# A change to a kernel

A Trainium2 kernel in raw Bass. Each change is traced through the code before it is run; then its result is given, and at the end why.

## The inputs

From the reference program:

~~~python
kernel_name = 'mk_vit_tower_postln_d2_tok_img768_r4_5e2490'
~~~

The reference program's inputs, by name, type and shape:

~~~text
x: float32 [16, 3, 96, 96]
L0_tok_conv_w: float32 [192, 3, 16, 16]
L0_tok_conv_b: float32 [192]
L0_tok_pos_table: float32 [1024, 192]
L0_attn_w_qkv: float32 [192, 576]
L0_attn_b_qkv: float32 [576]
L0_attn_w_proj: float32 [192, 192]
L0_attn_b_proj: float32 [192]
L0_ffn_ln1_g: float32 [192]
L0_ffn_ln1_b: float32 [192]
L0_ffn_in_w: float32 [576, 192]
L0_ffn_in_b: float32 [576]
L0_ffn_out_w: float32 [192, 192]
L0_ffn_out_b: float32 [192]
L0_ffn_mlp_w1: float32 [192, 768]
L0_ffn_mlp_b1: float32 [768]
L0_ffn_mlp_w2: float32 [768, 192]
L0_ffn_mlp_b2: float32 [192]
L0_ffn_ln2_g: float32 [192]
L0_ffn_ln2_b: float32 [192]
L0_ffn_gate_w: float32 [4, 192]
L0_ffn_gate_b: float32 [4]
L0_ffn_exp_w1: float32 [4, 192, 768]
L0_ffn_exp_b1: float32 [4, 768]
L0_ffn_exp_w2: float32 [4, 768, 192]
L0_ffn_exp_b2: float32 [4, 192]
L1_attn_Wq: float32 [192, 192]
L1_attn_bq: float32 [192]
L1_attn_Wk: float32 [192, 192]
L1_attn_bk: float32 [192]
L1_attn_Wv: float32 [192, 192]
L1_attn_bv: float32 [192]
L1_ffn_gumbel_weights: float32 [3]
L1_ffn_n1l_g: float32 [192]
L1_ffn_n1l_b: float32 [192]
L1_ffn_n1s_g: float32 [192]
L1_ffn_n1s_b: float32 [192]
L1_ffn_w_qkv: float32 [192, 576]
L1_ffn_w_proj: float32 [192, 192]
L1_ffn_b_proj: float32 [192]
L1_ffn_n2l_g: float32 [192]
L1_ffn_n2l_b: float32 [192]
L1_ffn_n2s_g: float32 [192]
L1_ffn_n2s_b: float32 [192]
L1_ffn_w_fc1: float32 [192, 768]
L1_ffn_b_fc1: float32 [768]
L1_ffn_w_fc2: float32 [768, 192]
L1_ffn_b_fc2: float32 [192]
~~~

## The kernel

This version passes the check below. Parts that the changes do not touch are left out, as marked.

~~~python
import numpy as np
import concourse.bass as bass
from concourse import mybir
from contextlib import ExitStack
F32 = mybir.dt.float32
F32R = mybir.dt.float32r
ALU = mybir.AluOpType
ACT = mybir.ActivationFunctionType
AX = mybir.AxisListType
IMAGES, IN_CH, SIDE_PX, PATCH = 16, 3, 96, 16
GRID = SIDE_PX // PATCH
SEQ = GRID * GRID
TOKENS = IMAGES * SEQ
DIM, HEADS, HIDDEN, EXPERTS = 192, 12, 768, 4
HEAD = DIM // HEADS
PATCH_K = IN_CH * PATCH * PATCH // 128
HALF = DIM // 2
TILE = 96
TILES = TOKENS // TILE
BLOCK = TOKENS // 2
BTILES = TILES // 2
HK = HIDDEN // 128
PAIRS = IMAGES // 2
BPAIRS = PAIRS // 2
PAIR = 2 * SEQ
SECOND = 64
ROWS = SECOND + SEQ
GROUP = 3
GROUPS = HEADS // GROUP
# ... lines 30 to 43 stand in the diff
GATE_AT = len(BROWS) * DIM
GUM_AT = GATE_AT + EXPERTS
# ... lines 46 to 52 stand in the diff
NCONST = GE_AT + EXPERTS * EXPERTS
MHA = {0: 0, 1: 1, 3: 2}
ROUNDS = ["M", "E0", "E1", "E2", "E3", "F"]
X_OF = {0: 0, 1: 1, 2: 4, 3: 5}
NORM_OF = {0: "a", 2: "c", 3: "n2"}
NORM_BEHIND = {("M", 0): "ln2", ("M", 1): "ln2", ("E3", 0): "b", ("E3", 1): "b", ("F", 0): "d", ("V2", 1): "d"}
def _front(a, b):
    return [("x", X_OF[a], b), ("k", a, b), ("q", a, b), ("vt", a, b)]
def _attend(a, b, before, norm, split, then):
    s, e, t, w = [[(n, a, b, i) for i in range(BPAIRS)] for n in "SETW"]
    v = [("v", a, b, j) for j in range(2)]
# ... lines 64 to 75 stand in the diff
    return [("h", rnd, b, i) for i in range(HK // 2)]
# ... lines 77 to 86 stand in the diff
    h = _hidden("E0", 0)
    o += [h[0], ("s", "M", 1), ("n", "ln2", 1), h[1], h[2], ("x", 3, 1), ("s", "E0", 0), ("gate", 1), ("ws", 2, 1)]
    h = _hidden("E0", 1)
    o += h[0:2] + [("comb",), h[2], ("ws", 3, 0)]
    for e in range(1, EXPERTS):
# ... lines 92 to 103 left out
        if e + 3 < len(ROUNDS):
            o += [("ws", e + 3, 0)]
    o += [("k", 2, 0), ("q", 2, 0), ("table", "exp"), ("s2", 0), ("e2", 0), ("s", "E3", 1), ("t2", 0), ("z2", 0),
          ("n", "b", 1), ("x", 4, 1), ("p", 2, 0), ("k", 2, 1), ("q", 2, 1), ("n", "c", 0), ("x", 5, 0), ("s2", 1), ("e2", 1)]
# ... lines 108 to 114 stand in the diff
    with_statistics = []
    for p in o:
        with_statistics.append(p)
        if p[0] == "p" and p[1] in NORM_OF:
# ... lines 119 to 126 left out
def _vector_order():
    o = list(ORDER)
    def move(piece, behind):
        o.remove(piece)
        o.insert(o.index(behind) + 1, piece)
    move(("h", "M", 0, 2), ("p", 1, 1))
    move(("h", "F", 0, 2), ("p", 3, 1))
    move(("s", "F", 0), ("h", "V1", 1, 2))
    move(("st", "d", 0), ("s", "F", 0))
    move(("n", "d", 0), ("h", "V2", 1, 2))
    move(("s", "E0", 0), ("comb",))
    move(("h", "M", 0, 0), ("W", 1, 1, 3))
    move(("h", "F", 0, 0), ("W", 3, 1, 3))
    move(("h", "E3", 1, 1), ("x", 4, 0))
# ... lines 141 to 146 stand in the diff
def _scalar_order():
    o = list(ORDER)
    h = ("h", "M", 0, 0)
    o.remove(h)
    o.insert(o.index(("T", 1, 1, 3)) + 1, h)
    o.insert(o.index(("T", 1, 1, 2)) + 1, ("table", "gelu"))
    return o
# ... lines 154 to 161 stand in the diff
}
def _emptying(piece):
# ... lines 164 to 170 stand in the diff
    if kind == "v":
        return GROUP
    return 1 if kind in ("c", "p", "gate", "ct", "cb", "s2", "t2", "z2") else None
GAINS = {1: (("ln1_g", "ln1_b"),) * 2, 3: (("ln2_g", "ln2_b"),) * 2,
# ... lines 175 to 187 left out
NORM_NO, NORMED_FIRST, NORMED = {}, {}, {}
# ... lines 189 to 195 left out
WIDTH = {"V1": KEEP[1], "V2": KEEP[2]}
# ... lines 197 to 207 left out
def tower(nc, x, conv_w, pos, qkv0, proj0, inw, outw, mw1, mw2, ew1, ew2, eb2, gw, qkv2, qkv3, proj3,
          fw1, fw2, cols, hcols, brows, const, out):
    ctx = ExitStack()
    with ctx:
        def sb(name, shape, dt=F32):
            return ctx.enter_context(nc.sbuf_tensor(name, shape, dt))
        def sem(name):
            return ctx.enter_context(nc.semaphore(name))
# ... lines 216 to 228 left out
        const_sb = sb("const_sb", [128, NCONST])
        ident = const_sb[:, ID_AT:ID_AT + 128]
        vmask = const_sb[0:GK, VM_AT:VM_AT + GROUPS * GW].rearrange("p (g w) -> p g w", g=GROUPS)
        amask = const_sb[0:PAIR, AM_AT:AM_AT + PAIR]
        gum = brows_sb[:, GUM_AT:GUM_AT + 3]
        gsum = sb("gsum", [128, 3])
# ... lines 235 to 243 stand in the diff
        NRM = sb("NRM", [TILE, TILES, DIM])
        XT = sb("XT", [HALF, 2, TOKENS])
        XS = [sb(f"XT_{part}", [HALF, 2, TOKENS], F32R) for part in ("hi", "lo")]
        VT3 = sb("VT3", [HALF, 2, IMAGES // 2, GROUP * SEQ])
        QT = sb("QT", [HALF, 2, TOKENS])
        KT = sb("KT", [HALF, 2, TOKENS])
        OT = KT
# ... lines 251 to 262 left out
        P = sb("P", [ROWS, 2, HEADS, SEQ])
        PT = sb("PT", [GK, 2, GROUPS, ROWS])
        O = sb("O", [ROWS, BPAIRS, DIM])
        mx = sb("mx", [ROWS, 2, HEADS])
# ... lines 267 to 285 left out
        R = ctx.enter_context(nc.psum_tensor("R", [128, 4, BANK], F32))
# ... lines 287 to 291 left out
        def gbanks(turn, parts, n):
            return G[TURN[turn] % 2][0:parts, :, 0:n]
        def bt(b):
            return slice(b * BTILES, (b + 1) * BTILES)
        def bc(b):
            return slice(b * BLOCK, (b + 1) * BLOCK)
        def col(name, half):
            return cols_sb[:, COLS.index(name), half:half + 1]
        def row(name, parts, n):
            i = BROWS.index(name)
            return brows_sb[0:parts, i * DIM:(i + 1) * DIM].unsqueeze(1).broadcast_to([parts, n, DIM])
        LOADS = [f"x{t}" for t in range(BTILES + 1)] + ["conv_w0", "conv_w1", "pos", "brows", "const", "cols", "qkv0", "qkv1", "qkv2", "qkv3", "proj0",
                 "proj1", "proj3", "hcols", "gw", "eb2"]
        loaded = {n: sem("loaded_" + n) for n in LOADS}
# ... lines 306 to 317 stand in the diff
        turned = sem("probs_transposed")
        pt_ready = sem("pt_ready")
        mixed = sem("mixed")
        o_ready = sem("o_ready")
# ... lines 322 to 341 left out
        eff = sem("scaled_weights")
        dve_step = sem("dve_step")
        pool_step = sem("pool_step")
# ... lines 345 to 350 stand in the diff
                eng.wait_ge(xs_hi, 2 * (i + 1))
                if turn[1:] in BOTH_X:
# ... lines 353 to 358 stand in the diff
            return (2 * MHA[a] + b) * BPAIRS + t
        def wait_hid_free(eng, rnd, b):
            n = HIDDEN_NO["h", rnd, b, 0]
            before = [h for h in list(HIDDEN_NO)[:n] if HID_AT[h[1], h[2]] == HID_AT[rnd, b]]
            if before:
                eng.wait_ge(rfull, BTILES * (SECOND_NO["s", before[-1][1], before[-1][2]] + 1))
        def wait_slot_free(eng, r, i):
            if r >= 2 and i == 0:
                wait_full(eng, ("h", ROUNDS[r - 2], 1, HK // 2 - 1))
            elif r >= 2:
                eng.wait_ge(rfull, BTILES * (SECOND_NO["s", ROUNDS[r - 2], 1] + 1))
        block = ctx.enter_context(nc.Block())
        @block.sync
        def _(sp):
            def load(name, dst, src):
                sp.dma_start(dst, src).then_inc(loaded[name], 16)
            def load_raw(i, src):
# ... lines 376 to 378 left out
                sp.dma_start(raw[i % 2][:], src).then_inc(raw_loaded[i % 2], 16)
# ... lines 380 to 394 left out
            wait_full(sp, ("vt", 0, 1))
# ... lines 396 to 398 left out
            wait_full(sp, ("vt", 1, 1))
# ... lines 400 to 416 left out
        def _(pe):
            mm, tr = nc.tensor.matmul, nc.tensor.transpose
            def idle(piece, bank):
                for i in range(IDLE.get(piece, 0)):
                    mm(bank[:, 0:128], ident, ident, start=True, stop=True)
# ... lines 422 to 429 left out
            def patches(b):
                if b == 0:
                    pe.wait_ge(loaded["conv_w0"], 16)
                g = gslots(("c", b), TILE, BTILES)
                for t in range(BTILES):
                    if b == 0 or t == 0:
                        pe.wait_ge(loaded[f"x{b * BTILES + t}"], 16)
# ... lines 437 to 439 left out
                    for k in range(PATCH_K):
                        if b == 0 and t == 0 and k == PATCH_K // 2:
                            pe.wait_ge(loaded["conv_w1"], 16)
# ... lines 443 to 449 left out
            def tokens_to_channels(k, b):
                turn = ("x", k, b)
                src = {0: H, 1: NRM, 2: Y, 3: NRM, 4: H, 5: NRM, 6: NRM}[k]
                claim(turn)
                if k == 0:
                    pe.wait_ge(loaded["const"], 16)
# ... lines 456 to 459 left out
                for t in range(BTILES):
                    if k not in (0, 2):
                        first = NORMED_FIRST[{1: "a", 3: "ln2", 4: "b", 5: "c", 6: "n2"}[k], b]
                        pe.wait_ge(normed, first - BTILES + t + 1)
# ... lines 464 to 467 left out
            def project(n, a, b):
                claim((n, a, b))
                if n == "k":
                    wait_emptied(pe, ("x", X_OF[a], b))
                    if a == 2:
                        pe.wait_ge(loaded[f"qkv{a}"], 16)
                    else:
                        pe.wait_ge(xs_lo, SPLIT_X.index((X_OF[a], b)) + 1)
                        pe.wait_ge(qs_hi, SPLIT_A.index(a) + 1)
                        pe.wait_ge(qs_lo, SPLIT_A.index(a) + 1)
# ... lines 478 to 489 left out
            def project_out(a, b):
# ... lines 491 to 495 left out
                if a != 2:
                    pe.wait_ge(loaded[f"proj{a}"], 16)
# ... lines 498 to 505 left out
            def values_of(a, b, j):
                turn = ("v", a, b, j)
                claim(turn)
                wait_emptied(pe, ("vt", a, b))
                g = gslots(turn, GK, 4)
                for i in range(4):
                    for k in range(2):
                        last = tr(g[:, i, k * HALF:(k + 1) * HALF], VT3[:, k, 4 * j + i, :], ident[0:HALF, 0:HALF])
                last.then_inc(full, 1)
            def scores(a, b, t):
# ... lines 516 to 565 stand in the diff
                turn = ("O", a, b)
                claim(turn)
                pe.wait_ge(o_ready, pair_no(a, b, BPAIRS))
                g = gbanks(turn, HALF, BPAIRS * 2 * SECOND)
# ... lines 570 to 592 left out
            def second(rnd, b, last_tile=False):
# ... lines 594 to 607 left out
                src = hid[HID_AT[rnd, b]]
# ... lines 609 to 624 left out
            def gate(b):
                pe.wait_ge(loaded["gw"], 16)
# ... lines 627 to 721 left out
        def _(act):
            A = nc.scalar.activation
            act_steps = [0]
            def out_of(turn, ins):
                ins.then_inc(emptied[TURN[turn] % 2], 1)
            def channels(k, b):
                turn = ("x", k, b)
                if (k, b) not in SPLIT_X:
                    return
                wait_full(act, turn)
                g = gbanks(turn, HALF, BLOCK)
                whole, upper = XT[:, :, bc(b)], XS[0][:, :, bc(b)]
                if k in GAINS and (k, b) not in BOTH_X:
                    for a in range(2):
                        gain, shift = GAINS[k][b]
                        A(whole[:, a, :], g[:, a, :], ACT.Identity, bias=col(shift, a), scale=col(gain, a)).then_inc(act_step, 1)
                        act_steps[0] += 1
                    act.wait_ge(act_step, act_steps[0])
                    A(upper, whole, ACT.Copy).then_inc(xs_hi, 2)
                    return
                for a in range(2):
                    if (k, b) in BOTH_X:
                        gain, shift = GAINS[k][b]
                        if a == 1:
                            act.wait_ge(xs_sum, 2 * BOTH_X.index((k, b)) + 1)
                        A(upper[:, a, :], g[:, a, :], ACT.Identity, bias=col(shift, a), scale=col(gain, a)).then_inc(xs_hi, 1)
                    else:
                        A(upper[:, a, :], g[:, a, :], ACT.Copy).then_inc(xs_hi, 1)
            def value_channels(a, b):
# ... lines 751 to 755 left out
                for k in range(2):
                    out_of(turn, A(VT3[:, k, :, :].rearrange("p i (r m) -> p i r m", r=GROUP),
                                   gbanks(turn, HALF, BLOCK)[:, k, :].rearrange("p (i m) -> p i m", m=SEQ)
                                   .unsqueeze(2).broadcast_to([HALF, IMAGES // 2, GROUP, SEQ]), ACT.Copy))
# ... lines 760 to 765 stand in the diff
                    if a == 3:
                        out_of(turn, A(dst, g[:, i, :], ACT.Copy))
                    else:
                        out_of(turn, A(dst, g[:, i, :], ACT.Identity, bias=col(f"A{a}_b{n}", i)))
            def weights(a, b, t):
                n = pair_no(a, b, t)
                p = P[:, n % 2, :, :].rearrange("p h m -> p (h m)")
                scale = HEAD ** -0.5
                if a == 0:
# ... lines 775 to 781 stand in the diff
            def copy_transposed(a, b, t):
                n = pair_no(a, b, t)
# ... lines 784 to 790 stand in the diff
                wait_full(act, turn)
                src = gslots(turn, GK, 4).rearrange("p i (g c) -> p i g c", g=GROUPS)
                at = b * IMAGES // 2 + 4 * j
                for h in range(GROUP):
                    ch = slice(h * HEAD, (h + 1) * HEAD)
                    out_of(turn, A(V[:, at:at + 4, :, ch], src[:, :, :, ch], ACT.Identity, bias=0.0,
                                   scale=vmask[:, 0, h * HEAD:h * HEAD + 1]))
            def attention_out(a, b):
                turn = ("O", a, b)
                wait_full(act, turn)
                for k in range(2):
                    src = gbanks(turn, HALF, BPAIRS * 2 * SECOND)[:, k, :].rearrange("p (i r) -> p i r", r=SECOND)[:, :, 0:SEQ]
                    dst = OT[:, k, bc(b)].rearrange("p (i m) -> p i m", m=SEQ)
                    out_of(turn, A(dst, src, ACT.Copy) if a == 3 else
                           A(dst, src, ACT.Identity, bias=col(f"A{a}_bv", k)))
            def gelu(rnd, b, i):
# ... lines 807 to 809 left out
                if n == 0:
                    act.wait_ge(loaded["hcols"], 16)
# ... lines 812 to 814 left out
                bias = HCOLS.index("F" if rnd in WIDTH else rnd)
                for u in range(2):
                    out_of(turn, A(tmp[:, u, :], gbanks(turn, 128, BLOCK)[:, u, :], ACT.Gelu,
                                   bias=hcols_sb[:, bias, 2 * i + u:2 * i + u + 1]))
# ... lines 819 to 823 left out
                dst = hid[HID_AT[rnd, b]][0][:, 2 * i:2 * i + 2, :]
                if (rnd, b) in BRANCH:
                    j = BRANCH[rnd, b]
                    A(dst, tmp, ACT.Identity, bias=0.0, scale=gum[:, j:j + 1]).then_inc(hid_hi, 1)
                else:
                    A(dst, tmp, ACT.Copy).then_inc(hid_hi, 1)
            for i in range(2):
                ks = slice(i * PATCH_K // 2, (i + 1) * PATCH_K // 2)
                act.dma_start(conv_sb[:, ks, :], conv_w[:, ks, :]).then_inc(loaded[f"conv_w{i}"], 16)
            act.dma_start(pos_sb, pos).then_inc(loaded["pos"], 16)
            act.dma_start(const_sb[:], const).then_inc(loaded["const"], 16)
            act.dma_start(brows_sb[:], brows.partition_broadcast(128)).then_inc(loaded["brows"], 16)
            act.dma_start(cols_sb[:], cols).then_inc(loaded["cols"], 16)
            act.wait_ge(loaded["conv_w0"], 16)
            act.wait_ge(loaded["conv_w1"], 16)
            A(conv_parts[0], conv_sb, ACT.Copy).then_inc(conv_hi, 1)
            act.wait_ge(loaded[f"x{BTILES}"], 16)
            for t in range(BTILES):
                A(patch_parts[0][:, t, :, :], xp_sb[:, 1, t, :, :], ACT.Copy).then_inc(conv_hi, 1)
            act.wait_ge(loaded["cols"], 16)
            act.wait_ge(loaded["const"], 16)
            A(idle[:], const_sb[:, 0:1], ACT.Exp)
            act.wait_ge(loaded["brows"], 16)
            for kind, *at in SCALAR_ORDER:
# ... lines 848 to 865 left out
                elif kind == "comb":
                    act.wait_ge(logit_diff, 1)
                    A(LE[:], LX[:], ACT.Tanh).then_inc(logit_tanh, 1)
# ... lines 869 to 886 left out
        def _(dve):
            v = nc.vector
            steps = [0]
            def link(ins):
                ins.then_inc(dve_step, 1)
                steps[0] += 1
                dve.wait_ge(dve_step, steps[0])
# ... lines 894 to 897 left out
            def row_statistics(src, ts):
                for t in ts:
                    v.bn_stats(bst[:, t, :], src[:, t, :]).then_inc(dve_step, 1)
                    steps[0] += 1
            def deviations(norm, ts):
# ... lines 903 to 910 left out
                v.tensor_scalar(shifted_var[:, 0, at], var, EPS, None, ALU.add).then_inc(stats, 1)
# ... lines 912 to 923 left out
            def normalise_tiles(dst, src, i, ts):
                for t in ts:
                    v.tensor_scalar(dst[:, t, :], src[:, t, :], mv[:, t, 0:1], rs[:, i, t:t + 1],
                                    ALU.subtract, ALU.mult).then_inc(normed, 1)
            def normalise(norm, b, residual=False):
                src = RB if norm == "b" else Y
                if norm in ("a", "c"):
                    dst, i = (H, 0) if residual else (NRM, 1)
                else:
                    dst, i = (NRM if norm in ("ln2", "n2") else H), 0
                ts = range(b * BTILES, (b + 1) * BTILES)
                if (norm, b) == LAST_NORM:
                    dve.wait_ge(rstd, NORM_NO[norm, b] + 2)
                    ts = ts[2:]
                else:
                    dve.wait_ge(rstd, NORM_NO[norm, b] + 1)
                normalise_tiles(dst, src, i, ts)
            def patch_rows(b):
                if b == 0:
                    dve.wait_ge(loaded["pos"], 16)
                    dve.wait_ge(loaded["brows"], 16)
# ... lines 945 to 947 left out
            def lower_part(k, b):
# ... lines 949 to 958 left out
                if (k, b) in BOTH_X:
                    wait_full(dve, turn)
                    gain, shift = GAINS[k][b]
                    for a in (1, 0):
                        if a == 0:
                            dve.wait_ge(xs_hi, 2 * i + 1)
                        v.tensor_scalar(whole[:, a, :], g[:, a, :], col(gain, a), col(shift, a), ALU.mult,
                                        ALU.add).then_inc(xs_sum, 1)
# ... lines 967 to 969 left out
            def qkv_upper(a):
                dve.wait_ge(loaded[f"qkv{a}"], 16)
                if a == 1:
                    wait_full(dve, ("c", 1))
                elif a == 3:
                    dve.wait_ge(rfull, BTILES * (SECOND_NO["s", "E3", 0] + 1))
                v.tensor_copy(qkv_parts[a][0], qkv_sb[a][:]).then_inc(qs_hi, 1)
# ... lines 977 to 999 stand in the diff
                v.tensor_tensor(O[:, t, :].rearrange("p (g s d) -> p g s d", g=GROUPS, s=GROUP),
                                o[:, :, 0:GV].rearrange("p g (s d) -> p g s d", s=GROUP),
                                rden[:, n % 2, :, :].unsqueeze(3).broadcast_to([ROWS, GROUPS, GROUP, HEAD]),
                                ALU.mult).then_inc(o_ready, 1)
            def add_projection(a, b):
                turn = ("p", a, b)
                wait_full(dve, turn)
                wait_resid(f"A{a}", b)
                out_of(turn, v.tensor_tensor(Y[:, bt(b), :], gslots(turn, TILE, BTILES), RB[:, bt(b), :], ALU.add))
            def hidden_lower(rnd, b, i):
                n = HIDDEN_NO["h", rnd, b, i]
                tmp = hid_tmp[:, n % 2, :]
                if rnd in WIDTH:
                    wait_emptied(dve, ("h", rnd, b, i))
                    j = BRANCH[rnd, b]
                    v.tensor_scalar(hid[HID_AT[rnd, b]][0][:, 2 * i:2 * i + 2, :].rearrange("p u t -> p (u t)"), tmp,
                                    gum[:, j:j + 1], None, ALU.mult).then_inc(hid_hi, 1)
# ... lines 1017 to 1028 left out
            def second_sum(rnd, b):
                no = SECOND_NO["s", rnd, b]
                width = WIDTH.get(rnd, DIM)
                norm = NORM_BEHIND.get((rnd, b))
                for i in range(BTILES):
                    t = b * BTILES + i
                    if i == 2 and norm:
                        dve.wait_ge(rfree, BTILES * no + 2)
                        row_statistics(RB if norm == "b" else Y, range(t - 2, t))
                        if (norm, b) == LAST_NORM:
                            dve.wait_ge(dve_step, steps[0])
                            deviations(norm, range(t - 2, t))
                            dve.wait_ge(rstd, NORM_NO[norm, b] + 1)
# ... lines 1042 to 1046 left out
                    if rnd in ("M", "F"):
                        if i == 0:
                            wait_resid(rnd, b)
                        ins = v.tensor_tensor(Y[:, t, :], ps, RB[:, t, :], ALU.add)
                    elif rnd in WIDTH:
# ... lines 1052 to 1055 left out
                        ins = v.tensor_tensor(Y[:, t, 0:width], second_half, Y[:, t, 0:width], ALU.add)
                    else:
                        e = int(rnd[1])
                        if i == 0:
# ... lines 1060 to 1063 left out
                            if e == 1:
                                wait_emptied(dve, ("cb", b))
                        ins = v.scalar_tensor_tensor(out=RB[:, t, :], in0=ps, scalar=comb[:, t, e:e + 1],
                                                     in1=RB[:, t, :], op0=ALU.mult, op1=ALU.add)
                    ins.then_inc(rfree, 1)
# ... lines 1069 to 1075 left out
            def rank():
                wait_emptied(dve, ("gate", 0))
                wait_emptied(dve, ("gate", 1))
# ... lines 1079 to 1094 left out
            def combine_weights():
                dve.wait_ge(logit_tanh, 1)
                v.scalar_tensor_tensor(out=comb[:], in0=LE[:], scalar=1.0, in1=L[:], op0=ALU.add,
                                       op1=ALU.mult).then_inc(comb_ready, 1)
                dve.wait_ge(comb_ready, 1)
            def single_softmax(b):
# ... lines 1101 to 1109 left out
                                ALU.subtract).then_inc(single, 1)
                dve.wait_ge(single_exp, b + 1)
                link(v.tensor_reduce(st1[:, 1, pairs], p, AX.X, ALU.add))
                link(v.reciprocal(st1[:, 2, pairs], st1[:, 1, pairs]))
# ... lines 1114 to 1121 stand in the diff
                dve.wait_ge(conv_hi, t + 2)
                v.tensor_tensor(patch_parts[1][:, t, :, :], xp_sb[:, 1, t, :, :], patch_parts[0][:, t, :, :].bitcast(F32),
                                ALU.subtract).then_inc(conv_lo, 1)
            for kind, *at in VECTOR_ORDER:
                if kind == "c":
                    patch_rows(*at)
                elif kind == "x":
                    if tuple(at) in SPLIT_X:
                        lower_part(*at)
                    if at[0] == 4:
# ... lines 1132 to 1139 stand in the diff
                    weights(*at)
                elif kind == "W":
                    normalise_mixed(*at)
                elif kind == "p":
# ... lines 1144 to 1164 left out
                elif kind == "cb":
                    b = at[0]
                    dve.wait_ge(rfree, BTILES * (SECOND_NO["s", "E0", b] + 1))
                    wait_full(dve, ("cb", b))
                    out_of(("cb", b), v.tensor_tensor(RB[:, bt(b), :], gslots(("cb", b), TILE, BTILES), RB[:, bt(b), :], ALU.add))
# ... lines 1170 to 1172 left out
        def _(pool):
            g = nc.gpsimd
            steps = [0]
            def link(ins):
                ins.then_inc(pool_step, 1)
                steps[0] += 1
                pool.wait_ge(pool_step, steps[0])
            def residual(stage, b):
                def add(first, second):
# ... lines 1182 to 1184 left out
                if stage == "A0":
                    wait_emptied(pool, ("c", b))
                    ins = add(H, row("A0_bp", TILE, BTILES))
                elif stage == "A1":
                    pool.wait_ge(normed, NORMED["a", b])
                    ins = add(H, row("A1_bp", TILE, BTILES))
                elif stage == "M":
                    wait_emptied(pool, ("p", 1, b))
                    ins = add(Y, row("mlp_b2", TILE, BTILES))
                elif stage == "E":
                    pool.wait_ge(rfree, BTILES * (SECOND_NO["s", "M", b] + 1))
                    ins = add(Y, H[:, bt(b), :])
                elif stage == "A2":
                    pool.wait_ge(normed, NORMED["b", b])
                    ins = add(H, row("A2_bv", TILE, BTILES))
                elif stage == "A3":
                    pool.wait_ge(normed, NORMED["c", b])
                    ins = add(H, row("A3_bp", TILE, BTILES) if b == 0 else small(0))
                else:
                    wait_emptied(pool, ("p", 3, b))
# ... lines 1205 to 1216 stand in the diff
                for i, (lo, hi) in enumerate(parts):
                    at = slice(b * BTILES + lo, b * BTILES + hi)
                    pool.wait_ge(stats, NORM_NO[norm, b] + 1 + i)
                    g.tensor_tensor(rs[:, 0:n, at], shifted_var[:, 0:n, at], mhalf[:, 0:n, lo:hi], ALU.pow).then_inc(rstd, 1)
            def weight_lower(r, i):
                pool.wait_ge(ws_hi, SPLIT_NO["ws", r, i] + 1)
                hi, lo = w_parts[r % 2][i]
                g.tensor_tensor(lo, raw[i][:], hi.bitcast(F32), ALU.subtract).then_inc(ws_lo, 1)
            def set_ones():
                ones = vmask[:, :, GV:GW].unsqueeze(1).broadcast_to([GK, IMAGES, GROUPS, GROUP])
                g.tensor_copy(V[:, :, :, GV:GW], ones).then_inc(ones_set, 1)
            def branch_sums():
# ... lines 1229 to 1234 left out
                pool.wait_ge(loaded["proj3"], 16)
                w = proj_sb[3]
                for a, lo, hi, s in ((0, 0, c1, gcol[:, 0:1]), (0, c1, c2, gsum[0:HALF, 1:2]),
                                     (0, c2, DIM, gsum[0:HALF, 0:1]), (1, 0, DIM, gsum[0:HALF, 0:1])):
                    g.tensor_scalar(proj3s_sb[:, a, lo:hi], w[:, a, lo:hi], s, None, ALU.mult).then_inc(eff, 1)
# ... lines 1240 to 1245 left out
            pool.wait_ge(loaded["const"], 16)
            pool.wait_ge(loaded["brows"], 16)
            for piece in ORDER:
                kind, *at = piece
                if kind == "p" and at[0] in NORM_OF:
# ... lines 1251 to 1258 stand in the diff
                    i = SPLIT_A.index(at[0])
                    pool.wait_ge(qs_hi, i + 1)
                    hi, lo = qkv_parts[at[0]]
                    g.tensor_tensor(lo, qkv_sb[at[0]][:], hi.bitcast(F32), ALU.subtract).then_inc(qs_lo, 1)
                elif piece == ("z2", 1):
                    wait_full(pool, piece)
# ... lines 1265 to 1272 left out
HID_AT = {(r, b): b for r in ROUNDS for b in range(2)}
HID_AT["V1", 1], HID_AT["V2", 1] = 0, 1
BRANCH = {("F", 1): 0, ("V1", 1): 1, ("V2", 1): 2}
def _constants():
# ... lines 1277 to 1283 stand in the diff
            s = p // SEQ
            c[p, at + s * HEAD:at + (s + 1) * HEAD] = 1
            c[p, at + GV + s] = 1
    for p in range(PAIR):
        for m in range(PAIR):
            c[p, AM_AT + m] = 0 if p // SEQ == m // SEQ else -1e30
    for e in range(EXPERTS):
        for f in range(EXPERTS):
# ... lines 1292 to 1297 stand in the diff
    at = np.searchsorted(boundaries, frac, side="right")
    return (at[:, None] * side + at).reshape(-1)
def kernel(**inputs):
    import concourse.bacc as _bacc
    from concourse.bass_utils import run_bass_kernel_spmd as _run
# ... lines 1303 to 1308 stand in the diff
    x = x.reshape(PATCH_K, 128, 2, BTILES, TILE).transpose(1, 2, 3, 0, 4)
    conv = a["L0_tok_conv_w"].reshape(DIM, PATCH_K, 128).transpose(2, 1, 0)
# ... lines 1311 to 1318 stand in the diff
    hcols = hcols.reshape(len(HCOLS), HK, 128).transpose(2, 0, 1)
    brows = np.concatenate([a["L0_tok_conv_b"], a["L0_attn_b_proj"], a["L0_ffn_out_b"], a["L0_ffn_mlp_b2"],
# ... lines 1321 to 1334 stand in the diff
    nc = _bacc.Bacc("TRN2", target_bir_lowering=False, num_devices=1)
    arrays, args = {}, []
    for name, v in ins.items():
# ... lines 1338 to 1344 left out
~~~

## The check

Each version is built for the chip and then run in the instruction-level simulator with its race detector on. The run must end, and the outputs must be finite and agree with the reference within bounds. A version can fail by a data race, a semaphore race, a deadlock, NaN or inf, wrong values, a read of memory that it has not written, or a refusal by the build. The simulator fills memory that was never written with NaN and refuses most reads of bytes that still belong to an earlier tile.

## Change 1, to the kernel above

~~~diff
--- before.py
+++ after.py
@@ -30,14 +30,17 @@
 GK = GROUP * SEQ
 GV = GROUP * HEAD
 GW = GV + GROUP
-HHEADS = HEADS // 2
-POOL_FROM = 5
+STRIP = 32
+STRIPS = HALF // STRIP
+SHEADS = STRIP // HEAD
+SCOLS = 2 * SHEADS * SEQ
+TURNED_BANK = STRIPS
 EPS = 1e-5
 WARM = 4
 BANK = 512
 SLOT = 256
 KEEP = (DIM, DIM // 2, DIM // 3)
-COLS = ["A0_bq", "A0_bk", "A0_bv", "ln1_g", "ln1_b", "A1_bq", "A1_bk", "A1_bv", "ln2_g", "ln2_b",
+COLS = ["A0_bq", "A0_bk0", "A0_bk1", "A0_bv", "ln1_g", "ln1_b", "A1_bq", "A1_bk0", "A1_bk1", "A1_bv", "ln2_g", "ln2_b",
         "A2_bq", "A2_bk", "n1l_g", "n1l_b", "n1s_g", "n1s_b", "n2l_g", "n2l_b", "n2s_g", "n2s_b"]
 HCOLS = ["M", "E0", "E1", "E2", "E3", "F"]
 BROWS = ["conv_b", "A0_bp", "A1_bp", "mlp_b2", "A2_bv", "A3_bp", "fc2_b"]
@@ -46,7 +49,7 @@
 NROWS = GUM_AT + 3
 ID_AT = 0
 HM_AT = ID_AT + 128
-VM_AT = HM_AT + HHEADS
+VM_AT = HM_AT + SHEADS
 AM_AT = VM_AT + GROUPS * GW
 GT_AT = AM_AT + PAIR
 GE_AT = GT_AT + EXPERTS * EXPERTS
@@ -64,12 +67,14 @@
     out = [] if not before else [("z2", before[1])] if before[0] == 2 else [("O", *before)]
     o = [s[0]] + out + [e[0], s[1], e[1]] + ([("p", *before)] if before else [])
     if then[-1][0] == "h" and then[0] == ("x", 2, 0):
-        return o + [t[0], then[0], s[2], v[0], e[2], t[1], s[3], v[1], e[3], w[0], then[2], t[2], w[1]] + split + [
-            t[3], w[2], w[3], then[3]]
-    o += [t[0], s[2], v[0], e[2]] + norm + [t[1], s[3]]
+        return o + [t[0], then[0], s[2], v[0], e[2], w[0], s[3], e[3], t[1], then[2], w[1], v[1], t[2]] + split + [
+            then[3], w[2], t[3], w[3]]
+    o += [t[0], s[2], v[0], e[2]] + norm + [w[0], s[3]]
     if then[-1][0] == "h":
-        return o + [w[0], then[0], e[3], t[2], v[1], w[1]] + split + [t[3], ("table", "gelu"), w[2], then[2], w[3], then[3]]
-    return o + [w[0], then[0], e[3], t[2], w[1], v[1]] + _residual_norm(norm) + [then[1], t[3], then[2], w[2]] + split + [then[3], w[3]]
+        return o + [then[0], e[3], t[1], v[1], w[1], t[2]] + split + [then[2], w[2], t[3], ("table", "gelu"), w[3], then[3]]
+    return o + [then[0], e[3], t[1], v[1], w[1]] + _residual_norm(norm) + [then[1], t[2], then[2], w[2]] + split + [then[3], t[3], w[3]]
+def _joined(first, second):
+    return first[:-1] + [second[0], first[-1]] + second[1:]
 def _residual_norm(norm):
     return [("nh",) + n[1:] for n in norm if n[1] in ("a", "c")]
 def _hidden(rnd, b):
@@ -77,10 +82,10 @@
 def _order():
     o = [("qs", 0), ("c", 0), ("c", 1), ("x", 0, 0), ("x", 0, 1), ("k", 0, 0), ("q", 0, 0), ("vt", 0, 0)]
     o += _attend(0, 0, (), [], [("ws", 0, 0), ("qs", 1)], [("nop",)] + _front(0, 1)[1:])
-    o += _attend(0, 1, (0, 0), [("n", "a", 0)], [("ws", 0, 1)], _front(1, 0))
-    o += _attend(1, 0, (0, 1), [("n", "a", 1)], [("ws", 1, 0)], _front(1, 1))
+    o = _joined(o, _attend(0, 1, (0, 0), [("n", "a", 0)], [("ws", 0, 1)], _front(1, 0)))
+    o = _joined(o, _attend(1, 0, (0, 1), [("n", "a", 1)], [("ws", 1, 0)], _front(1, 1)))
     h = _hidden("M", 0)
-    o += _attend(1, 1, (1, 0), [], [("ws", 1, 1)], [("x", 2, 0), ("nop",)] + h[0:2])
+    o = _joined(o, _attend(1, 1, (1, 0), [], [("ws", 1, 1)], [("x", 2, 0), ("nop",)] + h[0:2]))
     o += [("O", 1, 1), h[2], ("p", 1, 1), ("x", 2, 1), ("s", "M", 0)]
     h = _hidden("M", 1)
     o += [("n", "ln2", 0), h[0], h[1], ("x", 3, 0), h[2], ("gate", 0), ("ws", 2, 0)]
@@ -108,7 +113,7 @@
     o += _front(3, 0)[1:2] + [("nh", "c", 0)] + _front(3, 0)[2:] + [("t2", 1)]
     o += _attend(3, 0, (2, 1), [("n", "c", 1)], [], _front(3, 1))
     h = _hidden("F", 0)
-    o += _attend(3, 1, (3, 0), [("n", "n2", 0)], [], [("x", 6, 0), ("nop",)] + h[0:2])
+    o = _joined(o, _attend(3, 1, (3, 0), [("n", "n2", 0)], [], [("x", 6, 0), ("nop",)] + h[0:2]))
     o += [("O", 3, 1), h[2], ("p", 3, 1), ("n", "n2", 1), ("s", "F", 0), ("x", 6, 1), ("last tile", "F", 0), ("n", "d", 0)]
     o += _hidden("F", 1) + _hidden("V1", 1) + [("s", "F", 1)] + _hidden("V2", 1) + [("s", "V1", 1), ("s", "V2", 1)]
     o += [("n", "d", 1)]
@@ -141,6 +146,8 @@
     for a in MHA:
         for b in range(2):
             move(("S", a, b, 3), ("W", a, b, 0))
+        move(("S", a, 1, 0), ("W", a, 0, 3))
+    move(("S", 1, 0, 0), ("W", 0, 1, 3))
     move(("S", 1, 0, 3), ("x", 1, 1))
     move(("S", 3, 0, 3), ("x", 5, 1))
     return o
@@ -154,8 +161,7 @@
 VECTOR_ORDER = _vector_order()
 SCALAR_ORDER = _scalar_order()
 IDLE = {
-    ("gate", 0): 2, ("cb", 0): 2, ("cb", 1): 1, ("x", 1, 0): 3, ("x", 1, 1): 3, ("x", 5, 1): 3, ("k", 1, 0): 2,
-    ("k", 1, 1): 2, ("k", 3, 1): 2, ("T", 1, 1, 3): 3, ("W", 1, 1, 3): 3, ("T", 3, 1, 3): 8, ("W", 3, 1, 2): 2,
+    ("gate", 0): 2, ("cb", 0): 2, ("cb", 1): 1, ("T", 1, 1, 3): 3, ("W", 1, 1, 3): 3, ("T", 3, 1, 3): 8, ("W", 3, 1, 2): 2,
     ("x", 2, 1): 3, ("x", 3, 0): 2, ("x", 3, 1): 2, ("s", "E0", 0): 8, ("h", "E1", 0, 0): 1, ("s2", 0): 4,
     ("z2", 0): 2, ("x", 4, 1): 2, ("k", 3, 0): 4, ("z2", 1): 1, ("s", "F", 0): 4, ("h", "F", 1, 0): 3,
     ("s", "V1", 1): 1, ("s", "V2", 1): 1, ("h", "V2", 1, 1): 2, ("h", "V1", 1, 0): 2, ("h", "V1", 1, 1): 2,
@@ -164,7 +170,9 @@
     kind = piece[0]
     if kind == "x":
         return 0 if piece[1:] in SPLIT_X else 1
-    if kind in ("k", "q", "vt", "h"):
+    if kind == "k":
+        return 2 if piece[1] == 2 else 0
+    if kind in ("q", "vt", "h"):
         return 2
     if kind == "O":
         return 2
@@ -235,9 +243,9 @@
         gcol = sb("gcol", [HALF, 1])
         idle = sb("idle", [128, 1])
         browss = sb("browss", [128, 2, DIM])
-        keys = sb("keys", [128, 2 * IMAGES * HHEADS * SEQ])
-        xp_sb = keys[:, 0:PATCH_K * TOKENS].rearrange("p (b t k m) -> p b t k m", b=2, t=BTILES, k=PATCH_K)
-        KB = keys[0:HALF, :].rearrange("p (a i h m) -> p a i h m", a=2, i=IMAGES, h=HHEADS)
+        keys = sb("keys", [128, PATCH_K * TOKENS])
+        xp_sb = keys[:, :].rearrange("p (b t k m) -> p b t k m", b=2, t=BTILES, k=PATCH_K)
+        KB = sb("KB", [HALF, 2, IMAGES, SHEADS, SEQ])
         H = sb("H", [TILE, TILES, DIM])
         RB = sb("RB", [TILE, TILES, DIM])
         Y = sb("Y", [TILE, TILES, DIM])
@@ -306,12 +314,11 @@
         raw_loaded = [sem("raw_w1_loaded"), sem("raw_w2_loaded")]
         full = sem("turn_full")
         emptied = [sem("turn_emptied_0"), sem("turn_emptied_1")]
-        pad_set = sem("pad_set")
         ones_set = sem("ones_set")
         conv_hi, conv_lo = sem("conv_hi"), sem("conv_lo")
         warm_set = sem("warm_set")
+        kb_act = sem("keys_spread_act")
         kb_dve = sem("keys_spread_dve")
-        kb_pool = sem("keys_spread_pool")
         scored = sem("scored")
         shifted = sem("shifted")
         probs = sem("probs")
@@ -345,6 +352,12 @@
         done = sem("out_saved")
         def wait_full(eng, turn):
             eng.wait_ge(full, TURN[turn] + 1)
+        def wait_keys(eng, a, b):
+            eng.wait_ge(kb_act, 2 * (2 * MHA[a] + b + 1))
+            eng.wait_ge(kb_dve, 2 * (2 * MHA[a] + b + 1))
+        def key_spread(a, b, half, j):
+            g = gbanks(("k", a, b), HALF, BLOCK)[:, half, :].rearrange("p (i m) -> p i m", m=SEQ)
+            return KB[:, half, b * IMAGES // 2:(b + 1) * IMAGES // 2, j, :], g, const_sb[0:HALF, HM_AT + j:HM_AT + j + 1]
         def wait_emptied(eng, turn):
             if turn[0] == "x" and turn[1:] in SPLIT_X:
                 i = SPLIT_X.index(turn[1:])
@@ -353,6 +366,9 @@
                     eng.wait_ge(xs_sum, 2 * (BOTH_X.index(turn[1:]) + 1))
                 else:
                     eng.wait_ge(xs_lo, i + 1)
+                return
+            if turn[0] == "k" and turn[1] != 2:
+                wait_keys(eng, turn[1], turn[2])
                 return
             eng.wait_ge(emptied[TURN[turn] % 2], EMPTIED[turn])
         def pair_no(a, b, t):
@@ -516,50 +532,48 @@
                 n = pair_no(a, b, t)
                 if t == 0:
                     wait_emptied(pe, ("q", a, b))
-                    pe.wait_ge(kb_dve, POOL_FROM * (2 * MHA[a] + b + 1))
-                    pe.wait_ge(kb_pool, (HHEADS - POOL_FROM) * (2 * MHA[a] + b + 1))
-                if n == 0:
-                    pe.wait_ge(pad_set, 2)
-                if n >= 2:
-                    pe.wait_ge(shifted, n - 1)
-                for s in range(2):
-                    i = 2 * (b * BPAIRS + t) + s
-                    for k in range(2):
-                        last = mm(R[SECOND * s:SECOND * s + SEQ, n % 2, k * HHEADS * SEQ:(k + 1) * HHEADS * SEQ],
-                                  QT[:, k, i * SEQ:(i + 1) * SEQ],
-                                  KB[:, k, i, :, :].rearrange("p h m -> p (h m)"), start=True, stop=True)
+                    wait_keys(pe, a, b)
+                if n >= 1:
+                    pe.wait_ge(shifted, n)
+                for k in range(2):
+                    for s in range(2):
+                        i = 2 * (b * BPAIRS + t) + s
+                        m = SEQ if s else SECOND
+                        for g in range(STRIPS):
+                            strip = slice(g * STRIP, (g + 1) * STRIP)
+                            last = mm(R[SECOND * s:SECOND * s + m, g, k * SHEADS * SEQ:(k + 1) * SHEADS * SEQ],
+                                      QT[strip, k, i * SEQ:i * SEQ + m],
+                                      KB[strip, k, i, :, :].rearrange("p h m -> p (h m)"), start=True, stop=True)
                 last.then_inc(scored, 1)
             def transpose_probs(a, b, t):
                 n = pair_no(a, b, t)
                 if ("T", a, b, t) in IDLE:
-                    pe.wait_ge(shifted, n)
-                    idle(("T", a, b, t), R[:, (n + 1) % 2, :])
+                    pe.wait_ge(shifted, n + 1)
+                    idle(("T", a, b, t), R[:, 0, SCOLS:])
                 if n >= 1:
-                    pe.wait_ge(pt_ready, n)
+                    pe.wait_ge(o_ready, n)
                 if a == 0:
                     pe.wait_ge(shifted, n + 1)
                 else:
                     pe.wait_ge(probs, n + 1 - PAIRS)
                 for g in range(GROUPS):
-                    last = tr(R[0:GK, 2, g * ROWS:(g + 1) * ROWS],
+                    last = tr(R[0:GK, TURNED_BANK, g * ROWS:(g + 1) * ROWS],
                               P[:, n % 2, g * GROUP:(g + 1) * GROUP, :].rearrange("p h m -> p (h m)"),
                               ident[0:ROWS, 0:ROWS])
                 last.then_inc(turned, 1)
             def mix(a, b, t):
                 n = pair_no(a, b, t)
-                idle(("W", a, b, t), R[:, 0, :])
+                idle(("W", a, b, t), R[:, 0, SCOLS:])
                 pe.wait_ge(pt_ready, n + 1)
                 if t % 2 == 0:
                     wait_emptied(pe, ("v", a, b, t // 2))
                 if t == 0:
                     pe.wait_ge(ones_set, 2 if a == 3 else 1)
-                    pe.wait_ge(pad_set, 3 if a == 3 else 2)
-                if n >= 1:
-                    pe.wait_ge(o_ready, n)
-                for s in range(2):
-                    for g in range(GROUPS):
-                        last = mm(R[SECOND * s:SECOND * s + SEQ, 3, g * GW:(g + 1) * GW],
-                                  PT[:, n % 2, g, SECOND * s:SECOND * s + SEQ],
+                for g in range(GROUPS):
+                    for s in range(2):
+                        m = SEQ if s else SECOND
+                        last = mm(R[SECOND * s:SECOND * s + m, TURNED_BANK, g * GW:(g + 1) * GW],
+                                  PT[:, n % 2, g, SECOND * s:SECOND * s + m],
                                   V[:, 2 * (b * BPAIRS + t) + s, g, :], start=True, stop=True)
                 last.then_inc(mixed, 1)
             def transpose_out(a, b):
@@ -760,6 +774,14 @@
             def keys_or_queries(n, a, b):
                 turn = (n, a, b)
                 wait_full(act, turn)
+                if n == "k" and a != 2:
+                    for half in range(2):
+                        if half == 1:
+                            act.wait_ge(kb_dve, 2 * (2 * MHA[a] + b) + 1)
+                        dst, src, mask = key_spread(a, b, half, 0)
+                        bias = 0.0 if a == 3 else col(f"A{a}_bk0", half)
+                        A(dst, src, ACT.Identity, bias=bias, scale=mask).then_inc(kb_act, 1)
+                    return
                 g = gbanks(turn, HALF, BLOCK)
                 for i in range(2):
                     dst = (KT if n == "k" else QT)[:, i, bc(b)]
@@ -775,7 +797,8 @@
                     act.wait_ge(scored, n + 1)
                     if n >= 2:
                         act.wait_ge(turned, n - 1)
-                    A(p, R[0:ROWS, n % 2, 0:HEADS * SEQ], ACT.Square, bias=1.0, scale=scale).then_inc(shifted, 1)
+                    A(p.rearrange("p (g n) -> p g n", g=STRIPS), R[0:ROWS, 0:STRIPS, 0:SCOLS], ACT.Square, bias=1.0,
+                      scale=scale).then_inc(shifted, 1)
                 else:
                     act.wait_ge(shifted, n + 1)
                     A(p, p, ACT.Exp, scale=scale).then_inc(probs, 1)
@@ -784,7 +807,7 @@
                 act.wait_ge(turned, n + 1)
                 if n >= 2:
                     act.wait_ge(mixed, n - 1)
-                dst, src = PT[:, n % 2, :, :].rearrange("p g r -> p (g r)"), R[0:GK, 2, 0:GROUPS * ROWS]
+                dst, src = PT[:, n % 2, :, :].rearrange("p g r -> p (g r)"), R[0:GK, TURNED_BANK, 0:GROUPS * ROWS]
                 (A(dst, src, ACT.Identity, bias=1.0) if a == 0 else A(dst, src, ACT.Copy)).then_inc(pt_ready, 1)
             def values_of(a, b, j):
                 turn = ("v", a, b, j)
@@ -977,23 +1000,31 @@
             def spread_keys(a, b):
                 if a == 0:
                     dve.wait_ge(loaded["const"], 16)
-                wait_emptied(dve, ("k", a, b))
-                src = KT[:, :, bc(b)].rearrange("p a (i m) -> p a i m", m=SEQ)
-                for h in range(POOL_FROM):
-                    v.tensor_scalar(KB[:, :, b * IMAGES // 2:(b + 1) * IMAGES // 2, h, :], src,
-                                    const_sb[0:HALF, HM_AT + h:HM_AT + h + 1], None, ALU.mult).then_inc(kb_dve, 1)
+                    dve.wait_ge(loaded["cols"], 16)
+                wait_full(dve, ("k", a, b))
+                for half in (1, 0):
+                    if half == 0:
+                        dve.wait_ge(kb_act, 2 * (2 * MHA[a] + b) + 1)
+                    dst, src, mask = key_spread(a, b, half, 1)
+                    if a == 3:
+                        ins = v.tensor_scalar(dst, src, mask, None, ALU.mult)
+                    else:
+                        ins = v.tensor_scalar(dst, src, mask, col(f"A{a}_bk1", half), ALU.mult, ALU.add)
+                    ins.then_inc(kb_dve, 1)
             def weights(a, b, t):
                 n = pair_no(a, b, t)
                 dve.wait_ge(scored, n + 1)
-                s = R[0:ROWS, n % 2, 0:HEADS * SEQ].rearrange("p (h m) -> p h m", m=SEQ)
-                link(v.tensor_reduce(mx[:, n % 2, :], s, AX.X, ALU.max))
+                s = R[0:ROWS, 0:STRIPS, 0:SCOLS].rearrange("p g (h m) -> p g h m", m=SEQ)
+                m = mx[:, n % 2, :].rearrange("p (g h) -> p g h", g=STRIPS)
+                link(v.tensor_reduce(m, s, AX.X, ALU.max))
                 dve.wait_ge(turned, n - 1)
-                v.tensor_tensor(P[:, n % 2, :, :], s, mx[:, n % 2, :].unsqueeze(2).broadcast_to([ROWS, HEADS, SEQ]),
+                v.tensor_tensor(P[:, n % 2, :, :].rearrange("p (g h) m -> p g h m", g=STRIPS), s,
+                                m.unsqueeze(3).broadcast_to([ROWS, STRIPS, HEADS // STRIPS, SEQ]),
                                 ALU.subtract).then_inc(shifted, 1)
             def normalise_mixed(a, b, t):
                 n = pair_no(a, b, t)
                 dve.wait_ge(mixed, n + 1)
-                o = R[0:ROWS, 3, 0:GROUPS * GW].rearrange("p (g w) -> p g w", w=GW)
+                o = R[0:ROWS, TURNED_BANK, 0:GROUPS * GW].rearrange("p (g w) -> p g w", w=GW)
                 link(v.reciprocal(rden[:, n % 2, :, :], o[:, :, GV:GW]))
                 if t == 0 and n > 0:
                     wait_full(dve, ("O", (0, 1, 3)[(n - 1) // PAIRS], (n - 1) % PAIRS // BPAIRS))
@@ -1114,8 +1145,6 @@
                 v.tensor_tensor(p, p, st1[:, 2, pairs].unsqueeze(2).broadcast_to([PAIR, BPAIRS, PAIR]),
                                 ALU.mult).then_inc(single, 1)
             v.memset(QT[:, 0, :], 0.0).then_inc(warm_set, 1)
-            v.memset(R[32:64, 0:2, :], 1.0).then_inc(pad_set, 1)
-            v.memset(R[32:64, 3, :], 1.0).then_inc(pad_set, 1)
             dve.wait_ge(conv_hi, 1)
             v.tensor_tensor(conv_parts[1], conv_sb, conv_parts[0].bitcast(F32), ALU.subtract).then_inc(conv_lo, 1)
             for t in range(BTILES):
@@ -1132,8 +1161,6 @@
                         turn = ("x", *at)
                         wait_full(dve, turn)
                         out_of(turn, v.tensor_copy(XT[:, :, bc(at[1])], gbanks(turn, HALF, BLOCK)))
-                    if tuple(at) == (5, 0):
-                        v.memset(R[32:64, 3, :], 1.0).then_inc(pad_set, 1)
                 elif kind == "k" and at[0] != 2:
                     spread_keys(*at)
                 elif kind == "S" and at[0] > 0:
@@ -1205,12 +1232,6 @@
                     link(add(Y, H[:, bt(b), :]))
                     ins = add(RB, row("fc2_b", TILE, BTILES) if b == 0 else small(1))
                 ins.then_inc(resid, 1)
-            def spread_keys(a, b):
-                wait_emptied(pool, ("k", a, b))
-                src = KT[:, :, bc(b)].rearrange("p a (i m) -> p a i m", m=SEQ)
-                for h in range(POOL_FROM, HHEADS):
-                    g.tensor_scalar(KB[:, :, b * IMAGES // 2:(b + 1) * IMAGES // 2, h, :], src,
-                                    const_sb[0:HALF, HM_AT + h:HM_AT + h + 1], None, ALU.mult).then_inc(kb_pool, 1)
             def inverse_deviation(norm, b):
                 n = NORMS[norm]
                 parts = [(0, BTILES)] if (norm, b) != LAST_NORM else [(0, 2), (2, BTILES)]
@@ -1251,8 +1272,6 @@
                     inverse_deviation(NORM_OF[at[0]], at[1])
                 elif kind == "s" and tuple(at) in NORM_BEHIND:
                     inverse_deviation(NORM_BEHIND[tuple(at)], at[1])
-                elif kind == "k" and at[0] != 2:
-                    spread_keys(*at)
                 elif kind == "ws":
                     weight_lower(*at)
                 elif kind == "qs":
@@ -1277,7 +1296,7 @@
     c = np.zeros((128, NCONST), np.float32)
     c[:, ID_AT:ID_AT + 128] = np.eye(128)
     for p in range(HALF):
-        c[p, HM_AT + p // HEAD] = 1
+        c[p, HM_AT + p // HEAD % SHEADS] = 1
     for p in range(GK):
         for g in range(GROUPS):
             at = VM_AT + g * GW
@@ -1292,6 +1311,11 @@
             c[:, GT_AT + e * EXPERTS + f] = f > e
             c[:, GE_AT + e * EXPERTS + f] = f < e
     return c
+def _by_strip(w):
+    w = w.reshape(w.shape[:-1] + (STRIPS, 2, SHEADS, HEAD))
+    return np.moveaxis(w, -3, -4).reshape(w.shape[:-4] + (DIM,))
+def _spread(b, j):
+    return np.where(np.arange(DIM) // HEAD % SHEADS == j, b, np.float32(0))
 def _position_ids(n, side=32):
     boundaries = np.arange(1.0 / side, 1.0, 1.0 / side, dtype=np.float32)
     frac = np.arange(0.0, 1.0 - 1e-06, 1.0 / n, dtype=np.float32)
@@ -1303,6 +1327,8 @@
     a = {k: np.asarray(v) for k, v in inputs.items()}
     def channels(w):
         return w.reshape(2, HALF, -1).transpose(1, 0, 2)
+    def striped(w):
+        return np.concatenate([_by_strip(w[:, 0:DIM]), _by_strip(w[:, DIM:2 * DIM]), w[:, 2 * DIM:]], axis=1)
     def hidden(w):
         return w.reshape(HK, 128, -1).transpose(1, 0, 2)
     x = a["x"].reshape(IMAGES, IN_CH, GRID, PATCH, GRID, PATCH).transpose(1, 3, 5, 0, 2, 4)
@@ -1311,8 +1337,9 @@
     pos = a["L0_tok_pos_table"][_position_ids(GRID)]
     pos = np.concatenate([pos] * IMAGES).reshape(TILES, TILE, DIM).transpose(1, 0, 2)
     qb, ib = a["L0_attn_b_qkv"], a["L0_ffn_in_b"]
-    cols = [qb[0:DIM], qb[DIM:2 * DIM], qb[2 * DIM:], a["L0_ffn_ln1_g"], a["L0_ffn_ln1_b"], ib[0:DIM], ib[DIM:2 * DIM],
-            ib[2 * DIM:], a["L0_ffn_ln2_g"], a["L0_ffn_ln2_b"], a["L1_attn_bq"], a["L1_attn_bk"]]
+    k0, k1 = _by_strip(qb[DIM:2 * DIM]), _by_strip(ib[DIM:2 * DIM])
+    cols = [_by_strip(qb[0:DIM]), _spread(k0, 0), _spread(k0, 1), qb[2 * DIM:], a["L0_ffn_ln1_g"], a["L0_ffn_ln1_b"],
+            _by_strip(ib[0:DIM]), _spread(k1, 0), _spread(k1, 1), ib[2 * DIM:], a["L0_ffn_ln2_g"], a["L0_ffn_ln2_b"], a["L1_attn_bq"], a["L1_attn_bk"]]
     cols += [a["L1_ffn_" + n] for n in ("n1l_g", "n1l_b", "n1s_g", "n1s_b", "n2l_g", "n2l_b", "n2s_g", "n2s_b")]
     cols = np.stack(cols).reshape(len(COLS), 2, HALF).transpose(2, 0, 1)
     hcols = np.concatenate([a["L0_ffn_mlp_b1"][None], a["L0_ffn_exp_b1"], a["L1_ffn_b_fc1"][None]])
@@ -1321,14 +1348,14 @@
                             a["L1_attn_bv"], a["L1_ffn_b_proj"], a["L1_ffn_b_fc2"], a["L0_ffn_gate_b"],
                             a["L1_ffn_gumbel_weights"]])
     ins = {
-        "x": x, "conv_w": conv, "pos": pos, "qkv0": channels(a["L0_attn_w_qkv"]), "proj0": channels(a["L0_attn_w_proj"]),
-        "inw": channels(a["L0_ffn_in_w"].T), "outw": channels(a["L0_ffn_out_w"].T),
+        "x": x, "conv_w": conv, "pos": pos, "qkv0": channels(striped(a["L0_attn_w_qkv"])), "proj0": channels(a["L0_attn_w_proj"]),
+        "inw": channels(striped(a["L0_ffn_in_w"].T)), "outw": channels(a["L0_ffn_out_w"].T),
         "mw1": channels(a["L0_ffn_mlp_w1"]), "mw2": hidden(a["L0_ffn_mlp_w2"]),
         "ew1": a["L0_ffn_exp_w1"].reshape(EXPERTS, 2, HALF, HIDDEN).transpose(2, 0, 1, 3),
         "ew2": a["L0_ffn_exp_w2"].reshape(EXPERTS, HK, 128, DIM).transpose(2, 0, 1, 3), "eb2": a["L0_ffn_exp_b2"],
         "gw": channels(a["L0_ffn_gate_w"].T),
         "qkv2": channels(np.concatenate([a["L1_attn_Wq"].T, a["L1_attn_Wk"].T, a["L1_attn_Wv"].T], axis=1)),
-        "qkv3": channels(a["L1_ffn_w_qkv"]), "proj3": channels(a["L1_ffn_w_proj"]),
+        "qkv3": channels(striped(a["L1_ffn_w_qkv"])), "proj3": channels(a["L1_ffn_w_proj"]),
         "fw1": channels(a["L1_ffn_w_fc1"]), "fw2": hidden(a["L1_ffn_w_fc2"]),
         "cols": cols, "hcols": hcols, "brows": brows, "const": _constants(),
     }
~~~

### Trace

1. The diff, in order.
- Constants: STRIP=32, STRIPS=3, SHEADS=2, SCOLS=144, TURNED_BANK=3. COLS gains bk0/bk1, and the head mask narrows to 2 columns.
- `_attend` is reordered in all three branches. `_joined` puts the next block's S before the last W.
- `_vector_order` gains moves for S. IDLE loses some entries.
- `_emptying`: "k" gives 0 for layers other than 2.
- `keys` shrinks and `KB` becomes its own tensor. Semaphores `pad_set` and `kb_pool` go, and `kb_act` comes.
- `wait_keys` and `key_spread` are new, and `wait_emptied` gains a branch for k.
- scores: three row strips into R banks 0..2. T and W share R bank 3.
- ACT and DVE spread keys straight from G. Pool's spread and the pad memsets go.
- Host: `_by_strip`, `_spread`, and striped q/k weights and biases.

2. Do the host order and the chip order of heads agree? `_by_strip` reshapes to (3,2,2,16) and moves the axis of 2 ahead of the strips, so the new channel is k*96+g*32+j*16+d for original head 4g+2k+j. The scores output sits in bank g at column k*72+j*36+m, and the softmax reads it as head g*4+(2k+j). These agree, and V keeps its original order. The mask `p // HEAD % SHEADS` matches `_spread`. The stacked `cols` list follows COLS name by name.

3. Are the new matmuls legal? Row strips start at 0, 32 and 64, and outputs start at 0 (M=64) or 64 (M=36). Strip g only ever writes bank g, so two row tiles never share a bank, the case the Trainium skill's PSUM page warns of. The last even image is i=14, with query columns 504..567 of 576. For block 0, i=6 ends at 279, below 288. Rows 36..63 are now written by the matmul, which replaces the pad memsets, and no `pad_set` wait remains in the changed functions. The mix also writes 64 rows from PT, whose columns are all written.

4. Can ACT and DVE collide on a G bank while spreading keys? ACT takes half 0 and DVE half 1. ACT's half 1 waits `kb_dve >= base+1`, and DVE's half 0 waits `kb_act >= base+1`, with base 0,2,4,... per (a,b). Each first half needs `full` and, on DVE for layer 0, the `const` and `cols` loads, but nothing of the other engine's spread, so there is neither a cycle nor an overlap. KB is rewritten only after `full` of k, which PE issues behind the older scores of that block.

5. Is bank 3 safe for both T and W? T(n) waits `o_ready >= n`, which is the DVE read of mix n-1. W(n) waits `pt_ready >= n+1`, which is the ACT read of T(n). This needs W(t-1) ahead of T(t) on PE, and all three branches have w0,t1,w1,t2,w2,t3,w3.

6. The idle matmuls of T and W now always hit bank 0. For ("W",3,1,2), n=22, scores 23 is already out. DVE's S(3,1,3) stands behind W(3,1,0) and so before W(3,1,1). T(3,1,2) waited `o_ready >= 22`, whose increment comes from W(3,1,1). DVE is strict FIFO, so the bank 0 read is over. For ("W",1,1,3) all 16 shifts are done.

7. Operands: DVE reads R[0:100,0:3,0:144] as [100,3,4,36], one PSUM tensor with three free dimensions. The max output is [100,3,4]. The ACT Square has matching [100,3,144] shapes. These close.

8. Now the order of pieces, with every queue walked for block (1,1). `then` is `[("x", 2, 0), ("nop",)] + h[0:2]`, so the first branch runs: t0, x20, s2, v0, e2, w0, s3, e3, t1, h0, w1, v1, t2, ws, h1, w2, t3, w3. Before the change h1 came last, after t3.

9. Which G buffers do these take? `G[TURN[turn] % 2]` alternates over the turns x20, v0, h0, v1, h1. W, T, S, E and ws use R or no turn. Between ("h","M",0,0) and ("h","M",0,1) stands exactly one turn, v(1,1,1), so the two hidden turns share one G buffer. Before, the turns ran x20, v0, v1, h0, h1, and h1's buffer was v1's.

10. When is h0 emptied? `_emptying` gives 2 for "h", and `gelu` raises both through `out_of`. ACT follows `_scalar_order`, which is printed whole and unchanged: `o.remove(h)` and then `o.insert(o.index(("T", 1, 1, 3)) + 1, h)`. ACT's queue is thus: T(1,1,2), table gelu, ws, h1, T(1,1,3), h0. Here h1 now stands ahead of h0.

11. Does that close a cycle?
- PE at h1 needs the shared buffer, hence h0's two increments from ACT.
- ACT at h1 does `wait_full` on h1, which PE has not issued. Even without that, ACT's T(1,1,3) waits `turned >= 16`, from PE's T(1,1,3), which stands behind h1 on PE.
- ACT's h0 is behind both.

So PE h1 waits on ACT h0, ACT h0 is behind ACT h1, and ACT h1 waits on PE h1. No value can free it. The body of `claim` is left out. The shared buffer needs that wait, and the use of `EMPTIED` and of `wait_emptied`'s special cases shows turns are reclaimed by emptying. If it did not wait, PE would overwrite h0's banks unread.

12. Does the DVE or Pool order relax it? `emptied` for h0 comes only from ACT's gelu. DVE's h0 is moved behind W(1,1,3) and h1 stays before W(1,1,2), so DVE too would sit at h1. It helps nothing.

13. Do the sister places share it? In block (3,1) the order is h0, w2, t3, table, w3, h1. `_scalar_order` moves only the "M" piece, so ACT takes F's h0 before T(3,1,3), and PE issued that h0 earlier. That block would run. In block (1,0), x(1,1), v1, k, q and vt each claim a turn whose emptier stands earlier on its queue.

14. Weighing: the strip layout, biases, key spreading and bank sharing all close. The one fault is h(M,0,1) being hoisted ahead of T(1,1,3) while the ACT order still defers h(M,0,0) behind it, with both in one G buffer. It is met on every schedule, in the last attention block of layer 1. The forecast is a hang with PE at the claim for h1 and ACT at its `full` wait. Another outcome is the alternative only if the unseen `claim` does not wait.

Verdict before the run: it deadlocks (chance of passing: 6 in 100).

### Result

The version deadlocked.

~~~text
DeadlockException: Deadlock detected!
simulate(): machine quiescent with 50 timeline(s) still parked — deadlock:
  core 0 I-1037: parked on SemWait { wait: SyncWait { sync_type: semaphore, id: 123, ant_name: Some("turn_emptied_0"), wait_mode: sem_ge_imm, wait_value: Some(32), wait_reg: None }, receive_overhead_ns: 29 }
  core 0 I-3326: parked on SemWait { wait: SyncWait { sync_type: semaphore, id: 122, ant_name: Some("turn_full"), wait_mode: sem_ge_imm, wait_value: Some(35), wait_reg: None }, receive_overhead_ns: 8 }
~~~

## Trying a fix

Steps 9 to 11 found this fault. By the order's turns h(M,0,0) is 32 and h(M,0,1) is 34: `turn_emptied_0` >= 32 counts the former's two increments, and `turn_full` >= 35 is ACT waiting for the latter. The cure is to put `then[3]` behind `w3`, which also restores DVE's h0-before-h1 order.

~~~diff
--- before.py
+++ after.py
@@ -69,5 +69,5 @@
     if then[-1][0] == "h" and then[0] == ("x", 2, 0):
         return o + [t[0], then[0], s[2], v[0], e[2], w[0], s[3], e[3], t[1], then[2], w[1], v[1], t[2]] + split + [
-            then[3], w[2], t[3], w[3]]
+            w[2], t[3], w[3], then[3]]
     o += [t[0], s[2], v[0], e[2]] + norm + [w[0], s[3]]
     if then[-1][0] == "h":
~~~

PE now issues T(1,1,3) before it claims h1's buffer, so ACT can pass T(1,1,3) and empty h0. ACT and DVE both take h0 before h1. No turn stands between the two places, so turn numbers, buffers and emptying counts stay the same, and T and W still alternate in bank 3. The remaining risk is a fault in key spreading, strip numerics or a left-out line that the early hang hid; the trace closed the printed parts of these. Chance of passing: 81 in 100.

The patched version passed the check.

The run confirms that h(M,0,1) behind `w[3]` frees both queues and that blocks (1,1) and (3,1) then run through; the patched version was not run on a chip. It cures the fault: PE still waits for the emptying, but ACT can now reach it. It gives up that one hoist and keeps the rest of the change. The 32 does include h0's two increments: the even turns before h0 raise `turn_emptied_0` by 30, where x(2,0) adds none, being in the left-out `SPLIT_X` (otherwise the wait would be for 33). x(0,0) adds none either, because `project` looks it up in that list.

## Why change 1 failed

The rule comes from in-order queues and two alternating buffers: a turn may wait for its buffer only if the emptier does not stand, on its own queue, behind work that the waiting engine has yet to issue.

Two things protected these lines before the change. `then[3]` stood behind `t[3]`, so PE had issued T(1,1,3) before it claimed h1. No turn stood between h0 and h1 either, so they used different buffers. The change took away both, while `_scalar_order` kept h0 behind T(1,1,3).

The waits are real instructions on in-order queues, so a chip would hang too (not run).

The trace in hindsight. The forecast was right. Steps 8 to 11 decided it. Step 11 rested on the left-out body of `claim`; the parked wait on `turn_emptied_0` bears out that PE waits there, so the alternative in step 14 falls away. Step 12's remark that DVE would sit at h1 leans on left-out lines of `hidden_lower` and stays unproved, though nothing depends on it. The closings in steps 2 to 7 agree with the pass of the patched version, which keeps those lines. Step 13's claim that block (3,1) would run is borne out too, since the patched version leaves F's order on ACT as it was.

To carry over. When pieces are reordered in a list that also assigns alternating buffers, renumber the turns and compare each engine's separately patched order. A turn must not wait for a buffer whose emptier stands, on its own queue, behind anything that needs work the waiting engine issues later. That turn's own consumer is one case, and T(1,1,3) was another here.
